# A change to a kernel

A Trainium2 kernel in raw Bass. Each change is traced through the code before it is run; then its result is given, and at the end why.

## The inputs

From the reference program:

~~~python
kernel_name = 'mk_seq_postln_d2_jaxref_r8_24f7cb'
~~~

The reference program's inputs, by name, type and shape:

~~~text
L0_attn_x: float32 [4, 1024, 128]
L0_attn_Wqkv: float32 [384, 128]
L0_attn_bqkv: float32 [384]
L0_attn_Wproj: float32 [128, 128]
L0_attn_bproj: float32 [128]
L0_ffn_router_w: float32 [128, 14]
L0_ffn_rms_w: float32 [14, 128]
L0_ffn_w1: float32 [14, 128, 256]
L0_ffn_w2: float32 [14, 256, 128]
L0_ffn_rms_w_s: float32 [2, 128]
L0_ffn_w1_s: float32 [2, 128, 256]
L0_ffn_w2_s: float32 [2, 256, 128]
L1_attn_w_qkv: float32 [128, 384]
L1_attn_b_qkv: float32 [384]
L1_attn_a_q: float32 [8, 16]
L1_attn_b_q: float32 [16, 8]
L1_attn_a_v: float32 [8, 16]
L1_attn_b_v: float32 [16, 8]
L1_attn_w_proj: float32 [128, 128]
L1_attn_b_proj: float32 [128]
L1_ffn_w_gate: float32 [352, 128]
L1_ffn_w_up: float32 [352, 128]
L1_ffn_w_down: float32 [128, 352]
~~~

## The kernel

This version passes the check below. Parts that the changes do not touch are left out, as marked.

~~~python
from contextlib import ExitStack
import concourse.bass as bass
from concourse import mybir
F32 = mybir.dt.float32
BF16 = mybir.dt.bfloat16
F16 = mybir.dt.float16
I32 = mybir.dt.int32
ALU = mybir.AluOpType
ACT = mybir.ActivationFunctionType
AX = mybir.AxisListType
P = 128
ROWS, SEQ, C = 4, 1024, 128
TILES = ROWS * SEQ // P
JT = SEQ // P
H, HD = 16, 8
SCALE = HD ** -0.5
LN_EPS = 1e-5
CHUNK = 512
CHUNKS = ROWS * SEQ // CHUNK
# ... lines 20 to 22 left out
        self.eng, self.sem, self.base, self.k = eng, sem, 0, 0
# ... lines 24 to 29 left out
class Scope:
    def __init__(self, nc, ctx, tag):
        self.nc, self.ctx, self.tag = nc, ctx, tag
    def sb(self, name, shape, dtype=F32):
        return self.ctx.enter_context(self.nc.sbuf_tensor(f"{self.tag}_{name}", shape, dtype))
    def ps(self, name, shape, dtype=F32):
        return self.ctx.enter_context(self.nc.psum_tensor(f"{self.tag}_{name}", shape, dtype))
    def sem(self, name):
        return self.ctx.enter_context(self.nc.semaphore(f"{self.tag}_{name}"))
    def block(self):
        return self.ctx.enter_context(self.nc.Block())
def wait_count(eng, sem, count):
    if not (isinstance(count, int) and count <= 0):
        eng.wait_ge(sem, count)
def layer_norm_scale(dve, chain, stats, mean, rstd, tmp):
    half = P // 2
# ... lines 46 to 50 left out
    chain(dve.scalar_tensor_tensor(out=tmp[:, :], in0=tmp[:, :], scalar=0.25, in1=tmp[:, :], op0=ALU.mult,
                                   op1=ALU.mult))
    chain(dve.scalar_tensor_tensor(out=rstd[:, :], in0=rstd[:, :], scalar=1.0 / (2 * half), in1=tmp[:, :],
                                   op0=ALU.mult, op1=ALU.add))
# ... lines 55 to 65 left out
        ident = s.sb("ident", [P, P])
# ... lines 67 to 69 left out
        scores = s.sb("scores", [P, ROWS, ROWS, H])
        probs = s.sb("probs", [P, ROWS, ROWS, H])
        peak = s.sb("peak", [P, ROWS, H])
# ... lines 73 to 85 left out
        cleared = s.sem("cleared")
# ... lines 87 to 172 left out
            def exponent(j):
                sc.wait_ge(scores_ready, j + 1)
                wait_count(sc, pv_ready, j)
                sc.activation(probs[:, :, :, :], scores[:, :, :, :], ACT.Exp, scale=SCALE).then_inc(exp_ready, 1)
# ... lines 177 to 200 left out
            def weigh_values(j):
                pool.wait_ge(probs_ready, j + 1)
                wait_count(pool, heads_ready, j)
                for n in range(ROWS):
                    p_n = probs[:, n, :, :].rearrange("p m h -> p (m h)").unsqueeze(2).to_broadcast([P, ROWS * H, HD])
                    v = qkv[:, j, :, 2 * C:3 * C].rearrange("p m (h d) -> p m h d", d=HD)
                    o = pool.tensor_tensor(pv[:, n, :, :].rearrange("p m (h d) -> p (m h) d", d=HD),
                                           p_n, v, ALU.mult)
                o.then_inc(pv_ready, 1)
# ... lines 210 to 324 left out
EXPERTS = ROUTED + SHARED
HT = HIDDEN // P
# ... lines 327 to 332 left out
        self.peak = s.sb("peak", [P, 2, EXPERTS])
# ... lines 334 to 363 left out
        ident = s.sb("ident", [P, P])
# ... lines 365 to 370 left out
        minus = s.sb("minus", [P, EXPERTS])
        top = s.sb("top", [2 * EXPERTS, 1])
# ... lines 373 to 507 left out
        self.prob, self.left, self.hit, self.place, self.chosen = [
            s.sb(name, [P, TILES, ROUTED]) for name in ("prob", "left", "hit", "place", "chosen")]
        self.peak, self.first, self.total = [s.sb(name, [P, TILES]) for name in ("peak", "first", "total")]
def choose_experts(dve, chain, r, rms, logits, index, gates, down_inverse, shifted, exp_ready):
    prob, left, hit, place, chosen, peak, first, total = (
        r.prob, r.left, r.hit, r.place, r.chosen, r.peak, r.first, r.total)
# ... lines 514 to 525 left out
        chain(dve.scalar_tensor_tensor(out=place[:, :, :], in0=rank, scalar=-16.0, in1=hit[:, :, :],
                                       op0=ALU.add, op1=ALU.mult))
# ... lines 528 to 543 left out
INNER = 352
FB = 16
IB = INNER // FB
IT = 3
# ... lines 548 to 552 left out
    chain(dve.tensor_reduce(scale, values, AX.X, ALU.max, apply_absolute_value=True))
# ... lines 554 to 567 left out
def load_ffn_weights(sp, a, w_all, w_in):
    for i, name in enumerate(("w_gate", "w_up")):
        for t in range(IT):
            at = (i * IT + t) * P
# ... lines 572 to 585 left out
def stage_experts(nc, a, act, moe, w_all):
    with ExitStack() as ctx:
# ... lines 588 to 594 left out
        unit = s.sb("unit", [P, 2])
# ... lines 596 to 617 left out
        unit_set = s.sem("unit_set")
# ... lines 619 to 664 left out
        def _(pe):
            def up(e, slot, c):
# ... lines 667 to 670 left out
                at = slice(c * CHUNK, (c + 1) * CHUNK)
                for k in range(HT):
# ... lines 673 to 676 left out
                    mm = pe.matmul(out, w1_lo[:, slot, cols], moe.h_hi[:, at], start=False, stop=True)
                mm.then_inc(up_done, 1)
            def down(e, slot, c):
# ... lines 680 to 682 left out
                for t in range(TPC):
                    out = down_ps[c % 2][:, t, :]
                    cols = slice(t * P, (t + 1) * P)
                    for k in range(HT):
                        first, last = k == 0, k == HT - 1
                        pe.matmul(out, hidden_hi[:, c % 4, k, cols], w2_hi[:, slot, k, :], start=first, stop=False)
                        pe.matmul(out, hidden_hi[:, c % 4, k, cols], w2_lo[:, slot, k, :], start=False, stop=False)
                        mm = pe.matmul(out, hidden_lo[:, c % 4, k, cols], w2_hi[:, slot, k, :],
                                       start=False, stop=last)
                mm.then_inc(down_done, 1)
            def two_experts(ee, last=False):
                for slot in range(2):
                    e = 2 * ee + slot
                    for c in range(CHUNKS):
                        more, c2 = divmod(c + 2, CHUNKS)
# ... lines 698 to 707 left out
        def _(sc):
# ... lines 709 to 725 left out
            sc.activation(choice.prob[:, :, :], choice.prob[:, :, :], ACT.Exp).then_inc(exp_ready, 1)
# ... lines 727 to 733 left out
        def _(dve):
            chain = Chain(dve, dve_step)
            def keep_low(e, c):
                dve.wait_ge(hi_ready, CHUNKS * e + c + 1)
                dve.scalar_tensor_tensor(out=hidden_lo[:, c % 4, :, :].rearrange("p k x -> p (k x)"),
# ... lines 739 to 741 left out
                                         op0=ALU.mult, op1=ALU.subtract).then_inc(lo_ready, 1)
            def add(e, c):
# ... lines 744 to 746 left out
                for t in range(TPC):
                    tile = TPC * c + t
                    last = dve.scalar_tensor_tensor(
                        out=act[:, tile, :], in0=down_ps[c % 2][:, t, :], scalar=gates[:, tile, bass.ds(e, 1)],
                        in1=act[:, tile, :], op0=ALU.mult, op1=ALU.add)
                last.then_inc(added, 1)
# ... lines 753 to 767 left out
            one_expert(0, first=True)
# ... lines 769 to 772 left out
            with dve.Fori(1 + PIECES, EXPERTS - 1) as e:
# ... lines 774 to 780 left out
            add_last(CHUNKS - 1)
            vector_norm(dve, chain, act, stats, mean, rstd, shift, tmp, norm)
TERMS = 3
PAIRS = ROWS * H // 2
# ... lines 785 to 805 stand in the diff
        s = Scope(nc, ctx, "hd")
        ident = s.sb("ident", [P, P])
        mask = s.sb("mask", [P, P])
        w_k = s.sb("w_k", [P, C])
# ... lines 810 to 816 left out
        w_q = s.sb("w_q", [P, C])
        w_v = s.sb("w_v", [P, C])
        b_q = s.sb("b_q", [P, 1])
        b_v = s.sb("b_v", [1, C])
# ... lines 821 to 827 stand in the diff
        loaded = s.sem("loaded")
        lora_done = s.sem("lora_done")
        mix_ready = s.sem("mix_ready")
        folded = s.sem("folded")
# ... lines 832 to 838 left out
        high_ready = s.sem("high_ready")
        terms_ready = s.sem("terms_ready")
        cleared = s.sem("cleared")
        keys_set = s.sem("keys_set")
# ... lines 843 to 846 left out
        def _(sp):
            sp.dma_start(lora_a[:, :, :], a["lora_a"]).then_inc(loaded, 16)
            sp.dma_start(lora_b[:, :, :], a["lora_b"]).then_inc(loaded, 16)
            sp.dma_start(ident[:, :], a["ident"]).then_inc(loaded, 16)
            sp.dma_start(mask[:, :], a["head_mask"]).then_inc(loaded, 16)
            sp.dma_start(w_t[:, :, :], a["l1_w_qv_t"]).then_inc(loaded, 16)
            sp.dma_start(bias_qk[:, :], a["l1_b_qk"]).then_inc(loaded, 16)
            sp.dma_start(bias_v[:, :], a["l1_b_v"]).then_inc(loaded, 16)
            sp.dma_start(w_k[:, :], a["l1_w_k"]).then_inc(loaded, 16)
            def store(row, slot):
# ... lines 857 to 867 stand in the diff
                for slot in range(2):
                    store(row, slot)
        @block.tensor
        def _(pe):
            pe.wait_ge(loaded, 16 * LOADS)
            for i in range(2):
                mm = pe.matmul(qk_ps[0][:, i, 0:C], lora_a[:, i, :], lora_b[:, i, :], start=True, stop=True)
            mm.then_inc(lora_done, 1)
# ... lines 876 to 880 left out
            def turn(c, slot):
                wait_count(pe, x_kept, c - 1)
                for t in range(TPC):
                    mm = pe.transpose(turn_ps[slot][:, t * P:(t + 1) * P], act[:, TPC * c + t, :], ident[:, :])
                mm.then_inc(turned, 1)
            def project(c, slot):
# ... lines 887 to 892 left out
                for t in range(TPC):
                    pe.matmul(v_ps[slot][:, t, :], x_ch[:, slot, t * P:(t + 1) * P], w_v[:, :],
                              start=True, stop=False)
                    mm = pe.matmul(v_ps[slot][:, t, :], ones[:, :], b_v[:, :], start=False, stop=True)
                mm.then_inc(v_done, 1)
            pe.wait_ge(cleared, 1)
# ... lines 899 to 907 left out
        def _(sc):
            def keep_x(c, slot):
                sc.wait_ge(turned, c + 1)
                sc.activation(x_ch[:, slot, :], turn_ps[slot][:, :], ACT.Copy).then_inc(x_kept, 1)
            def keep_projected(row, slot):
# ... lines 913 to 915 left out
                sc.activation(full[:, slot, 0, :], qk_ps[slot][:, 0, :], ACT.Identity, bias=b_q[:, :],
                              scale=SCALE).then_inc(full_ready, 1)
                sc.activation(full[:, slot, 1, :], qk_ps[slot][:, 1, :], ACT.Identity,
                              bias=bias_qk[:, 1:2]).then_inc(full_ready, 1)
                sc.wait_ge(v_done, c + 1)
                sc.activation(vals[:, slot * TPC:(slot + 1) * TPC, bass.ts(row, 8), :]
                              .rearrange("p k q d -> p k (q d)"), v_ps[slot][:, :, :], ACT.Copy).then_inc(v_kept, 1)
# ... lines 923 to 928 left out
            with sc.Fori(1, ROWS - 1) as row:
                keep_x(2 * row + 1, 1)
                keep_projected(row, 0)
                keep_x(2 * row + 2, 0)
                keep_projected(row, 1)
            keep_x(CHUNKS - 1, 1)
            keep_projected(ROWS - 1, 0)
            keep_projected(ROWS - 1, 1)
        @block.gpsimd
# ... lines 938 to 954 stand in the diff
                chain(dve.scalar_tensor_tensor(out=mix[:, i, :], in0=qk_ps[0][:, i, 0:C], scalar=LORA_SCALE,
                                               in1=mask[:, :], op0=ALU.mult, op1=ALU.mult))
            chain(dve.tensor_tensor(mix[:, 0, :], mix[:, 0, :], ident[:, :], ALU.add))
            dve.tensor_tensor(mix[:, 1, :], mix[:, 1, :], ident[:, :], ALU.add).then_inc(mix_ready, 1)
# ... lines 959 to 961 left out
            chain(dve.tensor_scalar(b_q[:, :], v_ps[0][:, 0, 0:1], SCALE, None, ALU.mult))
            dve.tensor_copy(b_v[:, :], v_ps[1][0:1, 0, :]).then_inc(w_ready, 1)
            PER_CHUNK = 2
            def split(row, slot):
# ... lines 966 to 975 stand in the diff
            with dve.Fori(1, ROWS) as row:
                for slot in range(2):
                    chain.start(first + (2 * row - 2 + slot) * PER_CHUNK)
                    split(row, slot)
def take_quotients(dve, mixed, row, numer, denom, row_in, inverse_ready, mixed_ready, done=0):
    dve.wait_ge(row_in, 32)
    for half in range(2):
        at = slice(half * CHUNK, (half + 1) * CHUNK)
        dve.reciprocal(denom[:, at], denom[:, at]).then_inc(inverse_ready, 1)
        dve.wait_ge(inverse_ready, 2 * row + half + 1 - done)
        dve.tensor_tensor(mixed[:, row, at], numer[:, at], denom[:, at], ALU.mult).then_inc(mixed_ready, 1)
def stage_attention(nc, a, act, vals, mixed, queries, keys, q_dram, k_dram, o_dram, terms_out, pair_in,
                    identf, w_proj, proj_in):
    with ExitStack() as ctx:
# ... lines 990 to 996 stand in the diff
        out_sb = s.sb("out_sb", [P, 2, CHUNK])
# ... lines 998 to 1007 stand in the diff
        ident_ready = s.sem("ident_ready")
        cleared = s.sem("cleared")
# ... lines 1010 to 1021 stand in the diff
        out_stored = [s.sem(f"out_stored{i}") for i in range(2)]
        inverse_ready = s.sem("inverse_ready")
# ... lines 1024 to 1037 stand in the diff
                for hh in range(2):
                    for half in range(2):
                        at = VCOLS * (2 * hh + half)
                        sp.dma_start(o_dram[bass.ds(2 * q + hh, 1), :, half * CHUNK:(half + 1) * CHUNK],
                                     out_sb[at:at + 2 * HD, slot % 2, :]).then_inc(out_stored[slot % 2], 16)
            sp.dma_start(identf[:, :], a["ident"]).then_inc(ident_in, 16)
            sp.dma_start(w_proj[:, :], a["l1_w_proj"]).then_inc(proj_in, 16)
# ... lines 1045 to 1061 stand in the diff
            with sp.Fori(1, ITERS - 1) as i:
                for slot in range(SLOTS):
                    step(i, slot, False)
            for half in range(2):
                sp.wait_ge(out_stored[half], EARLY * (PAIRS // ROWS) // 2 * 64)
            for row in range(EARLY):
                for to, at in ((numer, 0), (denom, HD)):
                    sp.dma_start(to[:, row, :], o_dram[row * H:(row + 1) * H, at:at + HD, :]
                                 ).then_inc(row_back[row], 16)
            for slot in range(SLOTS):
                step(ITERS - 1, slot, True)
            for half in range(2):
# ... lines 1074 to 1129 stand in the diff
                        mm = pe.matmul(out_ps[at:at + VCOLS, :], values[:, slot % 2, kt, hh, :],
                                       weights[:, kt % 2, hh, half * CHUNK:(half + 1) * CHUNK],
                                       start=(kt == 0), stop=(kt == KT - 1), skip_group_check=True)
# ... lines 1133 to 1172 stand in the diff
                for slot in range(SLOTS):
                    step(i, slot, False)
            for slot in range(SLOTS):
# ... lines 1176 to 1256 stand in the diff
        LATE = ROWS - EARLY
        numer = s.sb("numer", [P, LATE, SEQ])
        denom = s.sb("denom", [P, LATE, SEQ])
        stats = s.sb("stats", [P, TILES, 6])
# ... lines 1261 to 1264 left out
        total_ps = [s.ps(f"total_ps{i}", [P, TPC, C]) for i in range(8)]
# ... lines 1266 to 1274 left out
        def _(sp):
            for row in range(EARLY, ROWS):
                for to, at in ((numer, 0), (denom, HD)):
                    sp.dma_start(to[:, row - EARLY, :], o_dram[row * H:(row + 1) * H, at:at + HD, :]
                                 ).then_inc(row_in[row - EARLY], 16)
        @block.tensor
        def _(pe):
            pe.wait_ge(proj_in, 16)
            for c in range(CHUNKS):
                wait_count(pe, mixed_ready, c + 1 - 2 * EARLY)
                for t in range(TPC):
                    at = (TPC * c + t) * P % SEQ
                    pe.matmul(total_ps[c][:, t, :], ident[:, :], act[:, TPC * c + t, :], start=True, stop=False)
                    mm = pe.matmul(total_ps[c][:, t, :], mixed[:, c // 2, at:at + P], w_proj[:, :],
                                   start=False, stop=True)
                mm.then_inc(projected, 1)
        @block.scalar
        def _(sc):
            for c in range(CHUNKS):
                sc.wait_ge(projected, c + 1)
                sc.activation(act[:, c * TPC:(c + 1) * TPC, :], total_ps[c][:, :, :], ACT.Copy).then_inc(summed, 1)
# ... lines 1296 to 1308 left out
def stage_ffn(nc, a, act, w_all, out):
    with ExitStack() as ctx:
        s = Scope(nc, ctx, "ff")
        ident = s.sb("ident", [P, P])
# ... lines 1313 to 1334 left out
        out_ps = s.ps("out_ps", [P, TPC, C])
        ident_in = s.sem("ident_in")
        cleared = s.sem("cleared")
# ... lines 1338 to 1379 left out
        def _(sp):
            sp.dma_start(ident[:, :], a["ident"]).then_inc(ident_in, 16)
            store_normed(sp, act, out, norm)
        @block.gpsimd
        def _(pool):
# ... lines 1385 to 1407 left out
            def step(c, slot):
                if here(c):
                    round_h(c, slot)
                if here(c + 2):
                    scale_x(c + 2, slot)
                if here(c):
                    scale_h(c, slot, range(0, 1))
                if here(c + 1):
                    divide_h(c + 1, 1 - slot)
                if here(c + 3):
                    divide_x(c + 3, 1 - slot)
                if here(c):
                    scale_h(c, slot, range(1, TPC))
# ... lines 1421 to 1423 left out
        def _(pe):
            def turn_x(c, slot):
                wait_count(pe, x_kept, c)
                pe.wait_ge(x_ready, c + 1)
                for t in range(TPC):
                    mm = pe.transpose(turn_ps[:, t * P:(t + 1) * P], x_q[:, slot, t, :], ident[:, :])
                mm.then_inc(x_turned, 1)
            def gate_up(c, slot):
                pe.wait_ge(x_kept, c + 1)
                for t in range(TPC):
                    wait_count(pe, gu_kept, TPC * c + t - 1)
                    for i in range(2):
                        mm = pe.matmul(gu_ps[t % 2][:, i, 0:INNER], x_ch[:, slot, t * P:(t + 1) * P],
                                       w_gu[:, i, 0:INNER], start=True, stop=True)
                    mm.then_inc(gu_done, 1)
            def turn_h(c, slot, t):
                pe.wait_ge(h_ready, TPC * c + t + 1)
                wait_count(pe, h_kept, TPC * c + t - 1)
                for k in range(IT):
                    mm = pe.transpose(h_ps[t % 2][:, k * P:(k + 1) * P], inner[:, slot, t, k * P:(k + 1) * P],
                                      ident[:, :])
                mm.then_inc(h_turned, 1)
            def down(c, slot, t):
# ... lines 1447 to 1451 left out
                for k in range(IT):
                    w = inner_width(k)
                    mm = pe.matmul(out_ps[:, t, :], h_ch[0:w, slot, t, k * P:(k + 1) * P], w_down[0:w, k, :],
# ... lines 1455 to 1457 left out
            def step(c, slot):
                if here(c + 2):
                    turn_x(c + 2, slot)
                    gate_up(c + 2, slot)
                if here(c):
                    turn_h(c, slot, 0)
                    turn_h(c, slot, 1)
                    for t in range(2, TPC):
                        turn_h(c, slot, t)
                        down(c, slot, t - 2)
                    down(c, slot, TPC - 2)
                    down(c, slot, TPC - 1)
            pe.wait_ge(ident_in, 16)
            for i in range(2):
                for t in range(IT):
                    at = (i * IT + t) * P
                    pe.transpose(gu_ps[0][:, i, t * P:(t + 1) * P], w_all[:, at:at + P], ident[:, :])
            for t in range(IT):
                w = inner_width(t)
                at = (2 * IT + t) * P
                mm = pe.transpose(h_ps[0][0:w, t * P:(t + 1) * P], w_all[:, at:at + w], ident[:, :])
# ... lines 1479 to 1483 left out
        def _(sc):
            def keep_x(c, slot):
                sc.wait_ge(x_turned, c + 1)
                sc.activation(x_ch[:, slot, :], turn_ps[:, :], ACT.Copy).then_inc(x_kept, 1)
            def gates(c, slot):
                wait_count(sc, inner_ready, c - 1)
                for t in range(TPC):
                    sc.wait_ge(gu_done, TPC * c + t + 1)
                    sc.activation(gate[:, slot, t, :], gu_ps[t % 2][:, 0, 0:INNER], ACT.Silu)
                    sc.activation(up[:, slot, t, :], gu_ps[t % 2][:, 1, 0:INNER], ACT.Copy).then_inc(gu_kept, 1)
            def keep_h(c, slot):
                for t in range(TPC):
                    sc.wait_ge(h_turned, TPC * c + t + 1)
                    sc.activation(h_ch[:, slot, t, :], h_ps[t % 2][:, 0:IT * P], ACT.Copy).then_inc(h_kept, 1)
            def keep_sum(c):
                sc.wait_ge(down_done, c + 1)
                sc.activation(act[:, bass.ts(c, TPC), :], out_ps[:, :, :], ACT.Copy).then_inc(summed, 1)
            def step(c, slot):
                if here(c + 2):
                    keep_x(c + 2, slot)
                    gates(c + 2, slot)
                if here(c):
                    keep_h(c, slot)
                    keep_sum(c)
            sc.wait_ge(w_turned, 1)
            for i in range(2):
                sc.activation(w_gu[:, i, :], gu_ps[0][:, i, 0:IT * P], ACT.Copy).then_inc(w_kept, 1)
            sc.activation(w_down[:, 0:IT - 1, :], h_ps[0][:, 0:(IT - 1) * P].rearrange("p (k c) -> p k c", c=C),
                          ACT.Copy).then_inc(w_kept, 1)
            sc.activation(w_down[0:TAIL, IT - 1, :], h_ps[0][0:TAIL, (IT - 1) * P:IT * P],
                          ACT.Copy).then_inc(w_kept, 1)
# ... lines 1515 to 1517 left out
        def _(dve):
# ... lines 1519 to 1543 left out
            def step(c, slot):
                if not isinstance(c, int):
                    chain.start(steady + PER * (c - first_steady))
                if here(c):
                    push_h(c, slot)
                if here(c + 2):
                    round_x(c + 2, slot)
                if here(c + 1):
                    multiply(c + 1, 1 - slot)
                    scale_of_h(c + 1, 1 - slot)
                if here(c + 3):
                    scale_of_x(c + 3, 1 - slot)
                if here(c - 1):
                    statistics(c - 1)
# ... lines 1558 to 1596 left out
def build(nc, a, out):
    with ExitStack() as ctx:
        act = ctx.enter_context(nc.sbuf_tensor("act", [P, TILES, C], F32))
        w_all = ctx.enter_context(nc.sbuf_tensor("w_all", [P, WC], F32))
# ... lines 1601 to 1605 left out
        q_dram = nc.dram_tensor("q_terms", (ROWS * C, TERMS, SEQ), BF16).ap()
        k_dram = nc.dram_tensor("k_terms", (ROWS * C, TERMS, SEQ), BF16).ap()
        o_dram = nc.dram_tensor("heads_out", (ROWS * H, 2 * HD, SEQ), F32).ap()
        with ExitStack() as attn:
            vals = attn.enter_context(nc.sbuf_tensor("vals", [P, KT, PAIRS, 2 * HD], F32))
            mixed = attn.enter_context(nc.sbuf_tensor("mixed", [P, ROWS, SEQ], F32))
            ident = attn.enter_context(nc.sbuf_tensor("identity", [P, P], F32))
# ... lines 1613 to 1620 stand in the diff
                stage_attention(nc, a, act, vals, mixed, queries, keys, q_dram, k_dram, o_dram,
                                terms_out, pair_in, ident, w_proj, proj_in)
            stage_project(nc, act, mixed, o_dram, ident, w_proj, proj_in)
        stage_ffn(nc, a, act, w_all, out)
        return
        with ExitStack() as inner:
            stored = inner.enter_context(nc.semaphore("stored"))
            block = inner.enter_context(nc.Block())
# ... lines 1629 to 1632 left out
def kernel(**inputs):
# ... lines 1634 to 1640 left out
    out = nc.dram_tensor("out", (ROWS * SEQ, C), F32, kind="ExternalOutput").ap()
    build(nc, a, out)
    r = run_bass_kernel_spmd(nc, [arrays], core_ids=[0])
    return np.asarray(r.results[0]["out"]).reshape(ROWS, SEQ, C)
~~~

## The check

Each version is built for the chip and then run in the instruction-level simulator with its race detector on. The run must end, and the outputs must be finite and agree with the reference within bounds. A version can fail by a data race, a semaphore race, a deadlock, NaN or inf, wrong values, a read of memory that it has not written, or a refusal by the build. The simulator fills memory that was never written with NaN and refuses most reads of bytes that still belong to an earlier tile.

## Change 1, to the kernel above

~~~diff
--- before.py
+++ after.py
@@ -785,21 +785,24 @@
 LORA_R, LORA_SCALE = 16, 2.0
 KT = JT
 SLOTS = 4
-STACK = TERMS * TERMS * HD
-SHIFT = 96
+HEAD_ROWS = P // 2
+CROSS = 4 * HD
+STACK = 6 * HD
+SHIFTED = STACK + 2
 EARLY = ROWS - 1
 VCOLS = 32
 def load_pair(sp, queries, keys, q_dram, k_dram, i, slot, pair_in):
     for hh in range(2):
         channels = bass.ts(2 * (SLOTS * i + slot) + hh, HD)
-        sp.dma_start(keys[0:STACK, slot, hh, :],
-                     k_dram[channels, :, :].rearrange("d t x -> (d t) x").unsqueeze(0)
-                     .to_broadcast([TERMS, HD * TERMS, SEQ])).then_inc(pair_in, 16)
-        for r in range(TERMS):
-            to = slice(r * HD * TERMS, (r + 1) * HD * TERMS)
-            sp.dma_start(queries[to, slot, hh, :], q_dram[channels, r:r + 1, :].to_broadcast([HD, TERMS, SEQ])
+        for part in range(2):
+            cross = slice(HEAD_ROWS * hh + 2 * HD * part, HEAD_ROWS * hh + 2 * HD * (part + 1))
+            sp.dma_start(keys[cross, slot, :], k_dram[channels, 1:3, :]).then_inc(pair_in, 16)
+            sp.dma_start(queries[cross, slot, :], q_dram[channels, part:part + 1, :].to_broadcast([HD, 2, SEQ])
                          ).then_inc(pair_in, 16)
-PAIR_LOADS = 2 * (1 + TERMS) * 16
+        outer = slice(HEAD_ROWS * hh + CROSS, HEAD_ROWS * hh + STACK)
+        sp.dma_start(keys[outer, slot, :], k_dram[channels, 0:2, :]).then_inc(pair_in, 16)
+        sp.dma_start(queries[outer, slot, :], q_dram[channels, 1:3, :]).then_inc(pair_in, 16)
+PAIR_LOADS = 2 * 6 * 16
 ROW_STORES = 2 * 16
 def stage_heads(nc, a, act, vals, queries, keys, q_dram, k_dram, terms_out, pair_in):
     with ExitStack() as ctx:
@@ -821,7 +824,7 @@
         x_ch = s.sb("x_ch", [P, 2, CHUNK])
         full = s.sb("full", [P, 2, 2, CHUNK])
         rest = s.sb("rest", [P, 2, 2, CHUNK])
-        terms = s.sb("terms", [P, 2, TERMS, 2, CHUNK], BF16)
+        terms = s.sb("terms", [P, 2, 2 * TERMS, CHUNK], BF16)
         turn_ps = [s.ps(f"turn_ps{i}", [P, CHUNK]) for i in range(2)]
         qk_ps = [s.ps(f"qk_ps{i}", [P, 2, CHUNK]) for i in range(2)]
         v_ps = [s.ps(f"v_ps{i}", [P, TPC, C]) for i in range(2)]
@@ -857,11 +860,10 @@
                 sp.wait_ge(terms_ready, 2 * row + slot + 1)
                 for part, dram in ((0, q_dram), (1, k_dram)):
                     sp.dma_start(dram[bass.ts(row, C), :, slot * CHUNK:(slot + 1) * CHUNK],
-                                 terms[:, slot, :, part, :]).then_inc(terms_out[slot], 16)
+                                 terms[:, slot, part * TERMS:(part + 1) * TERMS, :]).then_inc(terms_out[slot], 16)
             for row in range(2):
                 for slot in range(2):
                     store(row, slot)
-            sp.wait_ge(cleared, 2)
             sp.wait_ge(keys_set, 1)
             load_pair(sp, queries, keys, q_dram, k_dram, 0, 0, pair_in[0])
             with sp.Fori(2, ROWS) as row:
@@ -938,17 +940,16 @@
         def _(pool):
             def last_term(c, slot):
                 pool.wait_ge(high_ready, c + 1)
-                pool.tensor_tensor(terms[:, slot, 2, :, :], rest[:, slot, :, :], terms[:, slot, 1, :, :],
+                pool.tensor_tensor(terms[:, slot, 2:4, :], rest[:, slot, :, :], terms[:, slot, 0:6:5, :],
                                    ALU.subtract).then_inc(terms_ready, 1)
             pool.memset(ones[:, :], 1.0).then_inc(cleared, 1)
-            pool.memset(queries[:, :, :, :], 0.0).then_inc(cleared, 1)
             with pool.Fori(0, ROWS) as row:
                 for slot in range(2):
                     last_term(2 * row + slot, slot)
         @block.vector
         def _(dve):
             chain = Chain(dve, dve_step)
-            dve.memset(keys[:, :, :, :], 1.0).then_inc(keys_set, 1)
+            dve.memset(keys[:, :, :], 1.0).then_inc(keys_set, 1)
             dve.wait_ge(loaded, 16 * LOADS)
             dve.wait_ge(lora_done, 1)
             for i in range(2):
@@ -966,10 +967,10 @@
                 c = 2 * row + slot
                 dve.wait_ge(full_ready, 2 * c + 2)
                 wait_count(dve, terms_out[slot], ROW_STORES * row)
-                chain(dve.tensor_copy(terms[:, slot, 0, :, :], full[:, slot, :, :]))
-                chain(dve.tensor_tensor(rest[:, slot, :, :], full[:, slot, :, :], terms[:, slot, 0, :, :],
+                chain(dve.tensor_copy(terms[:, slot, 1:5:3, :], full[:, slot, :, :]))
+                chain(dve.tensor_tensor(rest[:, slot, :, :], full[:, slot, :, :], terms[:, slot, 1:5:3, :],
                                         ALU.subtract))
-                dve.tensor_copy(terms[:, slot, 1, :, :], rest[:, slot, :, :]).then_inc(high_ready, 1)
+                dve.tensor_copy(terms[:, slot, 0:6:5, :], rest[:, slot, :, :]).then_inc(high_ready, 1)
             split(0, 0)
             split(0, 1)
             first = chain.k
@@ -990,7 +991,8 @@
         s = Scope(nc, ctx, "at")
         ident = s.sb("ident", [P, P], BF16)
         values = s.sb("values", [P, 2, KT, 2, VCOLS])
-        peak = s.sb("peak", [P, 2, KT])
+        peak = s.sb("peak", [P, 2, 2, 2, KT])
+        top = s.sb("top", [P, 2, KT])
         minus = s.sb("minus", [P, 2, 2, KT], BF16)
         rows = s.sb("rows", [4 * KT, P], BF16)
         weights = s.sb("weights", [P, 2, 2, SEQ])
@@ -998,10 +1000,10 @@
         b_proj = s.sb("b_proj", [P, C])
         numer = s.sb("numer", [P, EARLY, SEQ])
         denom = s.sb("denom", [P, EARLY, SEQ])
-        score_ps = [s.ps(f"score_ps{i}", [P, SEQ]) for i in range(2)]
-        key_ps = [s.ps(f"key_ps{i}", [P, CHUNK]) for i in range(2)]
+        BANKS = 3
+        score_ps = [s.ps(f"score_ps{i}", [P, 2, CHUNK]) for i in range(2)]
+        key_ps = [s.ps(f"key_ps{i}", [P, CHUNK]) for i in range(BANKS)]
         out_ps = s.ps("out_ps", [P, CHUNK])
-        row_ps = s.ps("row_ps", [P, P], BF16)
         ident_in = s.sem("ident_in")
         bias_in = s.sem("bias_in")
         row_back = [s.sem(f"row_back{i}") for i in range(EARLY)]
@@ -1010,12 +1012,11 @@
         rows_in = [s.sem(f"rows_in{i}") for i in range(SLOTS)]
         score_done = s.sem("score_done")
         peak_done = s.sem("peak_done")
-        minus_step = s.sem("minus_step")
+        top_ready = s.sem("top_ready")
+        minus_high = s.sem("minus_high")
         minus_ready = s.sem("minus_ready")
-        rows_turned = s.sem("rows_turned")
-        rows_kept = s.sem("rows_kept")
-        key_done = s.sem("key_done")
-        exp_done = s.sem("exp_done")
+        tile_made = s.sem("tile_made")
+        tile_used = s.sem("tile_used")
         values_ready = s.sem("values_ready")
         pv_done = s.sem("pv_done")
         out_kept = s.sem("out_kept")
@@ -1024,14 +1025,23 @@
         mixed_ready = s.sem("mixed_ready")
         block = s.block()
         ITERS = PAIRS // SLOTS
-        LEAD = 11
-        TURN = 5
+        LEAD = 13
+        TURN = 4
+        TURNED = 4 * (TURN + 2) + 2
+        RING = 4 * KT + 1
+        UNITS = 2 * KT
+        def place(j):
+            return j + (j >= TURNED)
+        def made(q, at, last):
+            return 1 + RING * q + at - (1 if last and at > TURNED else 0)
         @block.sync
         def _(sp):
-            def send_rows(i, slot):
-                sp.wait_ge(rows_kept, SLOTS * i + slot + 1)
-                sp.dma_start(queries[SHIFT:SHIFT + 2, slot, :, :].rearrange("r h (q t) -> r (h q) t", t=P),
-                             rows[:, :]).then_inc(rows_in[slot], 16)
+            def send_rows(q, i, slot):
+                sp.wait_ge(tile_used, 1 if isinstance(q, int) and q == 0 else made(q - 1, TURNED, False) + 1)
+                for hh in range(2):
+                    at = HEAD_ROWS * hh + STACK
+                    sp.dma_start(queries[at:at + 2, slot, :].rearrange("r (q t) -> r q t", t=P),
+                                 rows[2 * KT * hh:2 * KT * (hh + 1), :]).then_inc(rows_in[slot], 16)
             def store(i, slot):
                 q = SLOTS * i + slot
                 sp.wait_ge(out_kept, q + 1)
@@ -1045,17 +1055,18 @@
             sp.dma_start(b_proj[:, :], a["l1_b_proj"].partition_broadcast(P)).then_inc(bias_in, 16)
             for slot in range(1, SLOTS - 1):
                 load_pair(sp, queries, keys, q_dram, k_dram, 0, slot, pair_in[slot])
-            send_rows(0, 0)
+            send_rows(0, 0, 0)
             for slot in range(2):
                 sp.wait_ge(terms_out[slot], ROW_STORES * ROWS)
             def step(i, slot, last):
+                q = SLOTS * i + slot
                 ahead = slot + SLOTS - 1
                 if not (last and ahead >= SLOTS):
-                    wait_count(sp, key_done, (SLOTS * i + slot) * KT * 4)
+                    sp.wait_ge(tile_made, made(q, 0, False))
                     to = ahead % SLOTS
                     load_pair(sp, queries, keys, q_dram, k_dram, i + ahead // SLOTS, to, pair_in[to])
                 if not (last and slot == SLOTS - 1):
-                    send_rows(i + (slot + 1) // SLOTS, (slot + 1) % SLOTS)
+                    send_rows(q + 1, i + (slot + 1) // SLOTS, (slot + 1) % SLOTS)
                 store(i, slot)
             for slot in range(SLOTS):
                 step(0, slot, False)
@@ -1074,56 +1085,76 @@
                 sp.wait_ge(out_stored[half], PAIRS // 2 * 64)
         @block.gpsimd
         def _(pool):
-            pool.memset(values[:, :, :, :, HD:2 * HD], 1.0).then_inc(cleared, 1)
-            pool.memset(values[:, :, :, :, 2 * HD:VCOLS], 0.0).then_inc(cleared, 1)
             def stage_values(q, slot):
                 pool.tensor_copy(values[:, slot, :, :, 0:HD],
                                  vals[:, :, bass.ds(q, 1), :].rearrange("p k q (h d) -> p k (q h) d", d=HD)
                                  ).then_inc(values_ready, 1)
+            def negate(q, slot):
+                pool.wait_ge(peak_done, UNITS * (q + 1))
+                pool.tensor_tensor(top[:, :, :], peak[:, slot, 0, :, :], peak[:, slot, 1, :, :],
+                                   ALU.max).then_inc(top_ready, 1)
+                pool.wait_ge(top_ready, q + 1)
+                wait_count(pool, tile_made, 1 + RING * (q - 1) + TURNED + 1 if not (isinstance(q, int) and q == 0)
+                           else 0)
+                pool.tensor_scalar(minus[:, :, 0, :], top[:, :, :], -1.0, None, ALU.mult).then_inc(minus_high, 1)
+                pool.wait_ge(minus_high, q + 1)
+                pool.scalar_tensor_tensor(out=minus[:, :, 1, :], in0=top[:, :, :], scalar=-1.0,
+                                          in1=minus[:, :, 0, :], op0=ALU.mult,
+                                          op1=ALU.subtract).then_inc(minus_ready, 1)
+            pool.memset(values[:, :, :, :, HD:2 * HD], 1.0).then_inc(cleared, 1)
+            pool.memset(values[:, :, :, :, 2 * HD:VCOLS], 0.0).then_inc(cleared, 1)
             stage_values(0, 0)
             stage_values(1, 1)
             pool.wait_ge(bias_in, 16)
             pool.tensor_tensor(act[:, :, :], act[:, :, :], b_proj[:, :].unsqueeze(1).to_broadcast([P, TILES, C]),
                                ALU.add)
+            negate(0, 0)
+            negate(1, 1)
             with pool.Fori(1, PAIRS // 2) as qq:
                 for slot in range(2):
                     pool.wait_ge(pv_done, KT * (2 * qq + slot - 1))
                     stage_values(2 * qq + slot, slot)
+                    negate(2 * qq + slot, slot)
         @block.tensor
         def _(pe):
-            def scores(i, slot, n, half, first=False):
-                m = (SLOTS * i + slot) * 2 * KT + n
-                hh, qt = divmod(n, KT)
-                if n == 0 and half == 0:
+            def scores(i, slot, n, first=False):
+                q = SLOTS * i + slot
+                qt, half = divmod(n, 2)
+                if n == 0:
                     pe.wait_ge(pair_in[slot], PAIR_LOADS * (i + 1))
-                if half == 0 and not first:
-                    pe.wait_ge(peak_done, m - 1)
-                mm = pe.matmul(score_ps[n % 2][:, half * CHUNK:(half + 1) * CHUNK],
-                               queries[0:SHIFT, slot, hh, qt * P:(qt + 1) * P],
-                               keys[0:SHIFT, slot, hh, half * CHUNK:(half + 1) * CHUNK], start=True, stop=True)
-                if half == 1:
-                    mm.then_inc(score_done, 1)
-            def turn_rows(i, slot):
+                if not first:
+                    pe.wait_ge(peak_done, q * UNITS + n - 1)
+                for hh in range(2):
+                    at = HEAD_ROWS * hh
+                    mm = pe.matmul(score_ps[half][:, hh, :], queries[at:at + STACK, slot, qt * P:(qt + 1) * P],
+                                   keys[at:at + STACK, slot, half * CHUNK:(half + 1) * CHUNK],
+                                   start=True, stop=True)
+                mm.then_inc(score_done, 1)
+            def turn_rows(q, at, first=False):
+                bank = at % BANKS
+                pe.wait_ge(minus_ready, q + 1)
+                if not first:
+                    pe.wait_ge(tile_used, made(q - 1, at - BANKS, False) + 1)
+                pe.transpose(key_ps[bank][0:4 * KT, 0:P // 2].bitcast(BF16),
+                             minus[:, :, :, :].rearrange("p h s q -> p (h s q)"), ident[:, :]).then_inc(tile_made, 1)
+            def by_key(i, slot, kt, n, last, first=False):
                 q = SLOTS * i + slot
-                wait_count(pe, rows_kept, q)
-                pe.wait_ge(minus_ready, q + 1)
-                pe.transpose(row_ps[0:4 * KT, :], minus[:, :, :, :].rearrange("p s h q -> p (s h q)"),
-                             ident[:, :]).then_inc(rows_turned, 1)
-            def by_key(i, slot, kt, n, first=False):
-                hh, half = divmod(n, 2)
+                half, hh = divmod(n, 2)
+                at = place(4 * kt + n)
                 if kt == 0 and n == 0:
-                    pe.wait_ge(rows_in[slot], 16 * (i + 1))
+                    pe.wait_ge(rows_in[slot], 32 * (i + 1))
                 if not first:
-                    pe.wait_ge(exp_done, ((SLOTS * i + slot) * KT + kt) * 4 + n - 1)
-                pe.matmul(key_ps[half][:, :], keys[0:SHIFT + 2, slot, hh, kt * P:(kt + 1) * P],
-                          queries[0:SHIFT + 2, slot, hh, half * CHUNK:(half + 1) * CHUNK],
-                          start=True, stop=True).then_inc(key_done, 1)
-            def weigh_values(i, slot, kt):
+                    pe.wait_ge(tile_used, made(q, at - BANKS, last) + 1)
+                lines = slice(HEAD_ROWS * hh, HEAD_ROWS * hh + SHIFTED)
+                pe.matmul(key_ps[at % BANKS][:, :], keys[lines, slot, kt * P:(kt + 1) * P],
+                          queries[lines, slot, half * CHUNK:(half + 1) * CHUNK],
+                          start=True, stop=True).then_inc(tile_made, 1)
+            def weigh_values(i, slot, kt, last):
                 q = SLOTS * i + slot
                 if kt == 0:
                     pe.wait_ge(values_ready, q + 1)
                     wait_count(pe, out_kept, q)
-                pe.wait_ge(exp_done, (q * KT + kt + 1) * 4)
+                pe.wait_ge(tile_used, made(q, place(4 * kt + 3), last) + 1)
                 for hh in range(2):
                     for half in range(2):
                         at = VCOLS * (2 * hh + half)
@@ -1133,40 +1164,34 @@
                 mm.then_inc(pv_done, 1)
             pe.wait_ge(cleared, 2)
             for n in range(2 * LEAD):
-                if n == 2 * KT:
+                if n == UNITS + 2:
                     pe.wait_ge(ident_ready, 1)
-                    turn_rows(0, 0)
-                for half in range(2):
-                    scores(0, n // (2 * KT), n % (2 * KT), half, first=(n == 0))
+                    turn_rows(0, BANKS - 1, first=True)
+                scores(0, n // UNITS, n % UNITS, first=(n < 2))
             for n in range(4):
-                by_key(0, 0, 0, n, first=(n < 2))
+                by_key(0, 0, 0, n, False, first=(n < 2))
+            for n in range(2):
+                by_key(0, 0, 1, n, False)
             def step(i, slot, last):
                 for kt in range(KT):
-                    ends = last and slot == SLOTS - 1 and kt == KT - 1
-                    i1, s1, kt1 = i, slot, kt + 1
-                    if kt1 == KT:
-                        i1, s1, kt1 = i + (slot + 1) // SLOTS, (slot + 1) % SLOTS, 0
-                    ahead, kt2 = divmod(kt + LEAD, KT)
-                    i2, s2 = i + (slot + ahead) // SLOTS, (slot + ahead) % SLOTS
-                    more = not (last and slot + ahead >= SLOTS)
-                    if more:
-                        scores(i2, s2, 2 * kt2, 0)
-                    if not ends:
-                        by_key(i1, s1, kt1, 0)
-                    if more:
-                        scores(i2, s2, 2 * kt2, 1)
-                        scores(i2, s2, 2 * kt2 + 1, 0)
-                    if not ends:
-                        by_key(i1, s1, kt1, 1)
+                    def tile(ahead, n):
+                        more, k = divmod(kt + ahead, KT)
+                        if not (last and slot + more >= SLOTS):
+                            by_key(i + (slot + more) // SLOTS, (slot + more) % SLOTS, k, n,
+                                   last and (slot + more) == SLOTS - 1)
+                    def unit(half):
+                        more, k = divmod(kt + LEAD, KT)
+                        if not (last and slot + more >= SLOTS):
+                            scores(i + (slot + more) // SLOTS, (slot + more) % SLOTS, 2 * k + half)
+                    tile(1, 2)
+                    weigh_values(i, slot, kt, last and slot == SLOTS - 1)
+                    tile(1, 3)
+                    unit(0)
+                    tile(2, 0)
+                    tile(2, 1)
+                    unit(1)
                     if kt == TURN and not (last and slot == SLOTS - 1):
-                        turn_rows(i + (slot + 1) // SLOTS, (slot + 1) % SLOTS)
-                    if more:
-                        scores(i2, s2, 2 * kt2 + 1, 1)
-                    if not ends:
-                        by_key(i1, s1, kt1, 2)
-                    weigh_values(i, slot, kt)
-                    if not ends:
-                        by_key(i1, s1, kt1, 3)
+                        turn_rows(SLOTS * i + slot + 1, TURNED)
             for slot in range(SLOTS):
                 step(0, slot, False)
             with pe.Fori(1, ITERS - 1) as i:
@@ -1176,81 +1201,66 @@
                 step(ITERS - 1, slot, True)
         @block.scalar
         def _(sc):
-            def exponent(i, slot, kt, first=False, between=None):
-                g = (SLOTS * i + slot) * KT + kt
-                for hh in range(2):
-                    if hh == 1 and between is not None:
-                        keep_rows(*between)
-                    for half in range(2):
-                        sc.wait_ge(key_done, 4 * g + 2 * hh + half + 1)
-                        if hh == 0 and half == 0 and not first:
-                            sc.wait_ge(pv_done, g - 1)
-                        sc.activation(weights[:, kt % 2, hh, half * CHUNK:(half + 1) * CHUNK], key_ps[half][:, :],
-                                      ACT.Exp).then_inc(exp_done, 1)
-            def keep_rows(i, slot, first=False):
+            def exponent(q, kt, n, last):
+                half, hh = divmod(n, 2)
+                at = place(4 * kt + n)
+                sc.wait_ge(tile_made, made(q, at, last) + 1)
+                if n == 0 and not (isinstance(q, int) and q == 0 and kt < 2):
+                    sc.wait_ge(pv_done, q * KT + kt - 1)
+                sc.activation(weights[:, kt % 2, hh, half * CHUNK:(half + 1) * CHUNK], key_ps[at % BANKS][:, :],
+                              ACT.Exp).then_inc(tile_used, 1)
+            def keep_rows(i, slot, at, first=False):
                 q = SLOTS * i + slot
-                sc.wait_ge(rows_turned, q + 1)
+                sc.wait_ge(tile_made, 1 if first else made(q - 1, at, False) + 1)
                 if not first:
-                    before = 16 * (i + 1) if slot else 16 * i
-                    wait_count(sc, rows_in[(slot - 1) % SLOTS], before)
-                sc.activation(rows[:, :], row_ps[0:4 * KT, :], ACT.Copy).then_inc(rows_kept, 1)
-            keep_rows(0, 0, first=True)
-            exponent(0, 0, 0, True)
-            def step(i, slot, last):
+                    wait_count(sc, rows_in[(slot - 1) % SLOTS], 32 * (i + 1) if slot else 32 * i)
+                sc.activation(rows[:, :], key_ps[at % BANKS][0:4 * KT, 0:P // 2].bitcast(BF16),
+                              ACT.Copy).then_inc(tile_used, 1)
+            def keep_out(q, slot):
+                sc.wait_ge(pv_done, KT * (q + 1))
+                wait_count(sc, out_stored[slot], 32 * (q - slot))
+                sc.activation(out_sb[:, slot, :], out_ps[:, :], ACT.Copy).then_inc(out_kept, 1)
+            keep_rows(0, 0, BANKS - 1, first=True)
+            def step(i, slot, last, first=False):
+                q = SLOTS * i + slot
+                ends = last and slot == SLOTS - 1
                 for kt in range(KT):
-                    ends = last and slot == SLOTS - 1
-                    after = (i + (slot + 1) // SLOTS, (slot + 1) % SLOTS)
-                    if kt < KT - 1:
-                        exponent(i, slot, kt + 1, between=after if kt == TURN and not ends else None)
-                    elif not ends:
-                        exponent(*after, 0)
+                    for n in range(4):
+                        if 4 * kt + n == TURNED and not ends:
+                            keep_rows(i + (slot + 1) // SLOTS, (slot + 1) % SLOTS, TURNED)
+                        if kt == 0 and n == 3 and not first:
+                            keep_out(q - 1, (slot - 1) % 2)
+                        exponent(q, kt, n, ends)
             for slot in range(SLOTS):
-                step(0, slot, False)
+                step(0, slot, False, first=(slot == 0))
             with sc.Fori(1, ITERS - 1) as i:
                 for slot in range(SLOTS):
                     step(i, slot, False)
             for slot in range(SLOTS):
                 step(ITERS - 1, slot, True)
+            keep_out(PAIRS - 1, 1)
         @block.vector
         def _(dve):
             dve.wait_ge(ident_in, 16)
             dve.tensor_copy(ident[:, :], identf[:, :]).then_inc(ident_ready, 1)
-            BEHIND = LEAD // KT + 1
-            def keep_out(q, slot):
-                dve.wait_ge(pv_done, KT * (q + 1))
-                wait_count(dve, out_stored[slot], 32 * (q - slot))
-                dve.tensor_copy(out_sb[:, slot, :], out_ps[:, :]).then_inc(out_kept, 1)
             def maxima(q, slot, first=False):
-                for n in range(2 * KT):
-                    hh, qt = divmod(n, KT)
-                    if n == 2 * (LEAD % KT) and not first:
-                        keep_out(q - BEHIND, (slot - BEHIND) % 2)
-                    dve.wait_ge(score_done, q * 2 * KT + n + 1)
-                    if n == 0:
-                        wait_count(dve, minus_ready, q)
-                    dve.tensor_reduce(peak[:, hh, qt:qt + 1], score_ps[n % 2][:, :], AX.X,
+                for n in range(UNITS):
+                    qt, half = divmod(n, 2)
+                    if n == 0 and not first:
+                        dve.wait_ge(top_ready, q - 1)
+                    dve.wait_ge(score_done, q * UNITS + n + 1)
+                    dve.tensor_reduce(peak[:, slot, half, :, qt:qt + 1], score_ps[half][:, :, :], AX.X,
                                       ALU.max).then_inc(peak_done, 1)
-                dve.wait_ge(peak_done, 2 * KT * (q + 1))
-                wait_count(dve, rows_turned, q)
-                dve.tensor_scalar(minus[:, 0, :, :], peak[:, :, :], -1.0, None, ALU.mult).then_inc(minus_step, 1)
-                dve.wait_ge(minus_step, q + 1)
-                dve.scalar_tensor_tensor(out=minus[:, 1, :, :], in0=peak[:, :, :], scalar=-1.0,
-                                         in1=minus[:, 0, :, :], op0=ALU.mult,
-                                         op1=ALU.subtract).then_inc(minus_ready, 1)
             def quotients(row):
                 take_quotients(dve, mixed, row, numer[:, row, :], denom[:, row, :], row_back[row],
                                inverse_ready, mixed_ready)
-            BEFORE = 4
-            for q in range(BEFORE):
-                maxima(q, q % 2, first=(q < BEHIND))
-            with dve.Fori(BEFORE // 2, PAIRS // 2) as qq:
+            for q in range(2):
+                maxima(q, q, first=True)
+            with dve.Fori(1, PAIRS // 2) as qq:
                 for slot in range(2):
                     maxima(2 * qq + slot, slot)
-            quotients(0)
-            keep_out(PAIRS - 2, 0)
-            for row in range(1, EARLY):
+            for row in range(EARLY):
                 quotients(row)
-            keep_out(PAIRS - 1, 1)
 def stage_project(nc, act, mixed, o_dram, ident, w_proj, proj_in):
     with ExitStack() as ctx:
         s = Scope(nc, ctx, "pj")
@@ -1613,8 +1623,8 @@
             w_proj = attn.enter_context(nc.sbuf_tensor("w_proj", [P, C], F32))
             proj_in = attn.enter_context(nc.semaphore("proj_in"))
             with ExitStack() as stacks:
-                queries = stacks.enter_context(nc.sbuf_tensor("queries", [P, SLOTS, 2, SEQ], BF16))
-                keys = stacks.enter_context(nc.sbuf_tensor("keys", [P, SLOTS, 2, SEQ], BF16))
+                queries = stacks.enter_context(nc.sbuf_tensor("queries", [P, SLOTS, SEQ], BF16))
+                keys = stacks.enter_context(nc.sbuf_tensor("keys", [P, SLOTS, SEQ], BF16))
                 terms_out = [stacks.enter_context(nc.semaphore(f"terms_out{i}")) for i in range(2)]
                 pair_in = [stacks.enter_context(nc.semaphore(f"pair_in{i}")) for i in range(SLOTS)]
                 stage_heads(nc, a, act, vals, queries, keys, q_dram, k_dram, terms_out, pair_in)
~~~

### Trace

1. The hunks in order.
 - Constants and `load_pair`: six 8-channel term products per head at partitions 64*hh; `STACK`=48, `SHIFTED`=50, `PAIR_LOADS`=192.
 - `terms` becomes [P, 2, 6, CHUNK]; the `store` slice changes; `wait_ge(cleared, 2)` and the memset of `queries` go; the `keys` memset becomes 3-D.
 - `last_term` and `split` use the strided term indices 2:4, 1:5:3 and 0:6:5.
 - Attention buffers: `peak` [P,2,2,2,KT], new `top`, `score_ps` [P,2,CHUNK] x2, `key_ps` x3, no `row_ps`; semaphores `top_ready`, `minus_high`, `tile_made`, `tile_used`.
 - SP: `send_rows` makes two DMAs and waits on the tile counts. GpSimd: new `negate`. PE: `scores`, `turn_rows`, `by_key` and `weigh_values` on a ring of three banks. ScalarE: `exponent`, `keep_rows`, `keep_out`. VectorE: `maxima` only, plus quotients.
 - `queries` and `keys` become [P, SLOTS, SEQ].

2. Terms. `split` puts the high part at 1 and 4 and the middle part at 0 and 5; `last_term` puts the low part at 2 and 3. So q_dram holds (mid, high, low) and k_dram holds (low, high, mid). In `load_pair`, part 0 pairs q mid with k high and mid, and part 1 pairs q high with the same two. The outer load pairs q (high, low) with k (low, high). These are the six leading products. Per head there are 2*2+2 = 6 loads, so 12*16 = 192 for a pair, which agrees with `PAIR_LOADS`.

3. Who writes the operand rows? `scores` reads partitions 0..47 and 64..111, all loaded. `by_key` reads two more rows per head: `keys` there holds 1.0 from the memset, and `queries` there is filled by `send_rows`, waited for by `pe.wait_ge(rows_in[slot], 32 * (i + 1))`. Rows 50..63 are not read, so dropping the `queries` memset and its wait leaves no unwritten read. `cleared` still reaches 1 for `pe.wait_ge(cleared, 1)`.

4. PSUM: scores 2*2 banks, key tiles 3, out 1, total 8. The two heads use row tiles at 0 and 64. The Trainium skill's PSUM page says two TensorE writes from different row tiles of one tiling mode into one bank and quadrant collide when nothing orders them. Here `score_ps[half][:, hh, :]` gives each head its own bank, and consecutive key tiles use different `at % BANKS`. The transpose writes 64 fp32 words viewed as 128 bf16, from partition 0, inside one bank; the ISA-side form is a bf16 transpose of bf16 input, which that page allows.

5. Score reuse: unit n waits `peak_done >= q*16 + n - 1`, which is the completion of unit n-2, the last user of `score_ps[half]`. The reduce over [P,2,512] writes two values to `peak[:, slot, half, :, qt:qt+1]`, and `negate` takes the maximum over half. `minus` is [p, h, s, q], transposed to rows h*16+s*8+q; `rows[16*hh:16*hh+16]` goes to r=s. The order agrees.

6. Ring numbers. TURN=4, so TURNED = 4*6+2 = 26; RING = 33; `made(q, at)` = 1 + 33q + at is a tile's zero-based index. Count by hand:
 - `turn_rows(0, 2, first=True)` brings `tile_made` to 1.
 - The prologue `by_key` tiles j=0..5 bring it to 7.
 - Step q=0 makes, per kt, tiles (kt+1: 2, 3) and (kt+2: 0, 1), four each. After kt=0..4 that is 20 more, j=6..25, so `tile_made` = 27.
 - At the end of kt=4, `turn_rows(1, 26)` is issued, and its completion would bring 28.
 - The next tile j=26 takes at=27, which agrees with `place`.

7. Bank reuse: at=2 waits `made(0,-1)+1` = 1, the `keep_rows` of the first transpose in bank 2. at=0 of ring q waits 33q-1, the use of at=30 of ring q-1. 33 is a multiple of 3, so banks line up. In the last ring, at=29 waits 33q+28, which is the use of tile 27, made two tiles earlier; it is stricter than needed but reachable.

8. Is `top` overwritten while the previous `negate` still reads it? The write for q+1 follows peak_done 16(q+2). PE issues the last units of pair q+1 only after `turn_rows(q)`, which waited `minus_ready >= q + 1`. For q=0 this is the wait at unit n = 18 of the prologue, before unit 31. That reuse is ordered.

9. Is `minus` guarded against the transpose that still reads it? `negate(q)` should follow the transpose of q-1. The line is `wait_count(pool, tile_made, 1 + RING * (q - 1) + TURNED + 1 ...)`. For q=0 it is 0. For q=1 it is 1 + 0 + 26 + 1 = 28. By step 6 the 28th increment is the transpose of pair 1, while the transpose of pair 0 was already the first.

10. Follow it. `turn_rows(1, 26)` begins with `pe.wait_ge(minus_ready, q + 1)` with q=1, so it needs 2. `minus_ready` is incremented only by the last instruction of `negate`. `negate(0, 0)` gives 1. `negate(1, 1)` must give 2, yet stands earlier, at `tile_made >= 28`, before it writes `minus` at all.

11. Could another tile supply the 28th? PE is one instruction stream; tile at=27 comes in kt=5, behind the blocked wait for `minus_ready`. ScalarE and SP never increment `tile_made`. So PE waits for Pool and Pool waits for PE. The argument is not an off-by-one in `tile_made`: six prologue tiles, twenty step tiles and one transpose make exactly 27.

12. Do both engines reach those waits? Pool's `negate(1,1)` needs `peak_done >= 32`. PE issues 26 units in the prologue and two in each kt of step 0, so unit 31 is issued in kt=2; VectorE's `maxima(1, 1, first=True)` has no top wait. `top_ready` reaches 2 and Pool stops at 28. On the PE side, `rows_in[0]` reaches 32 after `keep_rows(0, 0, ...)`, and `weigh_values` for kt 0..4 needs `tile_used` up to `made(0,19)+1` = 21, which ScalarE supplies. ScalarE needs `pv_done` from two kt back, also supplied. PE therefore arrives at `turn_rows(1)` and stops.

13. The others pile up: ScalarE's `keep_rows` waits for `tile_made` 28, and SP's `send_rows` for q=1 waits for `tile_used` 28. No engine can move.

14. Remaining places: `scalar_tensor_tensor` on Pool has SBUF operands only, and its same-engine reads follow `top_ready` and `minus_high` waits. For `tensor_reduce`, the two outputs match the two heads. `keep_out` on ScalarE waits for `pv_done` 8(q+1), and PE's kt=0 of the next pair waits for `out_kept`; exponent tiles n=0..2 of that pair do not depend on it, and n=3 comes after it, without a cycle.

15. Weighing: no race or bad read is found ahead of the cycle in steps 9 to 12, which holds on every schedule. A builder refusal of the bitcast view or the Pool instruction is the only rival, and nothing printed shows one. The forecast is that the run stops in pair 1 of the attention stage, with Pool and PE waiting on each other.

Verdict before the run: it deadlocks (chance of passing: 2 in 100).

### Result

The version was refused by the build.

~~~text
AssertionError: tensor_tensor on nc.gpsimd: max with in0 dt.float32, in1 dt.float32 and out dt.float32 has no Pool-engine datapath: with a floating-point out the Pool engine runs only pow, or add, subtract and mult on floating-point inputs (neuron-cc: NCC_IBIR766 "the Pool engine only supports pow/add/subtract/mult for float TensorTensor", or NCC_IXCG966 / NCC_IXCG083 when in0 is a 32- or 64-bit integer); use nc.vector.tensor_tensor
  line 1631, in build: stage_attention(nc, a, act, vals, mixed, queries, keys, q_dram, k_dram, o_dram,
  line 1086, in stage_attention: @block.gpsimd
  line 1111, in _: negate(0, 0)
  line 1094, in negate: pool.tensor_tensor(top[:, :, :], peak[:, slot, 0, :, :], peak[:, slot, 1, :, :],
~~~

## Trying a fix

The message refuses `ALU.max` in the `tensor_tensor` that opens `negate`: in a float32 `tensor_tensor` Pool runs only pow, add, subtract and mult. The change moved the peak maximum to Pool, so that maximum has to run on VectorE, which already writes both halves of `peak`. `top` then needs a handover in each direction: `top_ready` forward, `minus_ready` back. Steps 9 to 12 also found a fault the build never reached: `negate(1, 1)` waits for 28, the transpose of its own pair. Transpose q-1 brings `tile_made` to 1 for q=1 and to 28 + 33*(q-2) from q=2 on. The Pool `scalar_tensor_tensor` fuses mult and subtract, and nothing printed shows that Pool accepts this form; an add and a mult give the same value, -(top + high).

~~~diff
--- before.py
+++ after.py
@@ -1091,15 +1091,11 @@
                                  ).then_inc(values_ready, 1)
             def negate(q, slot):
-                pool.wait_ge(peak_done, UNITS * (q + 1))
-                pool.tensor_tensor(top[:, :, :], peak[:, slot, 0, :, :], peak[:, slot, 1, :, :],
-                                   ALU.max).then_inc(top_ready, 1)
                 pool.wait_ge(top_ready, q + 1)
-                wait_count(pool, tile_made, 1 + RING * (q - 1) + TURNED + 1 if not (isinstance(q, int) and q == 0)
-                           else 0)
+                wait_count(pool, tile_made, q if isinstance(q, int) else made(q - 2, TURNED, False) + 1)
                 pool.tensor_scalar(minus[:, :, 0, :], top[:, :, :], -1.0, None, ALU.mult).then_inc(minus_high, 1)
-                pool.wait_ge(minus_high, q + 1)
-                pool.scalar_tensor_tensor(out=minus[:, :, 1, :], in0=top[:, :, :], scalar=-1.0,
-                                          in1=minus[:, :, 0, :], op0=ALU.mult,
-                                          op1=ALU.subtract).then_inc(minus_ready, 1)
+                pool.wait_ge(minus_high, 2 * q + 1)
+                pool.tensor_tensor(top[:, :, :], top[:, :, :], minus[:, :, 0, :], ALU.add).then_inc(minus_high, 1)
+                pool.wait_ge(minus_high, 2 * q + 2)
+                pool.tensor_scalar(minus[:, :, 1, :], top[:, :, :], -1.0, None, ALU.mult).then_inc(minus_ready, 1)
             pool.memset(values[:, :, :, :, HD:2 * HD], 1.0).then_inc(cleared, 1)
             pool.memset(values[:, :, :, :, 2 * HD:VCOLS], 0.0).then_inc(cleared, 1)
@@ -1252,4 +1248,8 @@
                     dve.tensor_reduce(peak[:, slot, half, :, qt:qt + 1], score_ps[half][:, :, :], AX.X,
                                       ALU.max).then_inc(peak_done, 1)
+                dve.wait_ge(peak_done, UNITS * (q + 1))
+                wait_count(dve, minus_ready, q)
+                dve.tensor_tensor(top[:, :, :], peak[:, slot, 0, :, :], peak[:, slot, 1, :, :],
+                                  ALU.max).then_inc(top_ready, 1)
             def quotients(row):
                 take_quotients(dve, mixed, row, numer[:, row, :], denom[:, row, :], row_back[row],
~~~

Pool now runs only mult and add in `negate`, and waits for the transpose of the pair before. The new VectorE wait for `minus_ready` at q closes no cycle: `negate(q-1)` needs `pv_done` for pair q-3, and PE issues unit 15 of pair q in step q-2. PSUM and SBUF totals do not move. The remaining risk lies in lines the build has not traced yet: the bitcast transpose into `key_ps`, the strided reduce, and a race that the refusal hid. Chance of passing: 70 in 100.

The patched version passed the check.

The run confirms that the patched version builds and passes; it was not run on a chip. The patch cures the refusal and corrects the wait of steps 9 to 12, giving up the maximum on Pool. Neither the `scalar_tensor_tensor` replacement nor the `minus_ready` wait was tested alone. "needs a handover" is too strong for `minus_ready`: step 8's PE order supplies it. "unit 15 of pair q in step q-2" is false: step q-1, kt=2; by then `turn_rows` for pair q-1 has already waited for `minus_ready` at q, so the new wait still closes no cycle. "moved the peak maximum to Pool" is too broad: VectorE still reduces each half, and only the new maximum of the two halves was on Pool.

## Why change 1 failed

The deciding rule, an operation list for floating-point `tensor_tensor` on Pool, comes from the builder's message and holds whatever the semaphores do. Before the change, one `dve.tensor_reduce` on the Vector engine took the whole maximum over SEQ columns, so no Pool instruction needed that operation; the Pool `tensor_tensor` calls printed there use multiply and subtract, and the bias is an add.

On a chip. The build refuses this version, so no program exists and nothing reaches a chip.

The trace in hindsight. Step 14 stopped short. What it says of `scalar_tensor_tensor`, "SBUF operands only" and the semaphore waits, is true, but it never tested the operation of the first `tensor_tensor` in `negate`. Step 15 then said of a refusal that "nothing printed shows one". The printed lines give the engine, the operation and F32 buffers, which was reason to ask whether Pool accepts that operation; the operation list itself is printed only in the message.

The deadlock of steps 9 to 12 recounts correctly from the code: the increments before `turn_rows(1, 26)` are 1 + 6 + 20 = 27. The build stopped first, so no run showed that deadlock. A build refusal comes before any cycle at run time, so step 15's forecast of a stop in pair 1 was false.

The patched version has neither fault. Its Pool wait is 1 at q=1 and `made(q - 2, TURNED, False) + 1` in the loop, which is 28 at q=2, already supplied by the transpose of pair 1.

To carry over. When elementwise work is put on Pool, whether moved there or new, check the ALU operation and dtypes of each instruction against what Pool accepts, as well as its memory spaces: a float `tensor_tensor` with max is refused. Do this before ranking run-time faults, since a build refusal precedes them.
